# A change to a kernel

A Trainium2 kernel in raw Bass. Each change is traced through the code before it is run; then its result is given, and at the end why.

## The inputs

From the reference program:

~~~python
kernel_name = 'mk_recurrent_d2_jaxref_r8_415e50'
~~~

The reference program's inputs, by name, type and shape:

~~~text
L0_attn_x: float32 [8, 512, 128]
L0_attn_Wg: float32 [128, 128]
L0_attn_bg: float32 [128]
L0_attn_Wv: float32 [128, 128]
L0_attn_bv: float32 [128]
L0_attn_Wd: float32 [128, 128]
L0_attn_bd: float32 [128]
L0_ffn_macro_w: float32 [128, 4]
L0_ffn_micro_w: float32 [4, 128, 2]
L0_ffn_gate_w: float32 [8, 128, 256]
L0_ffn_up_w: float32 [8, 128, 256]
L0_ffn_down_w: float32 [8, 256, 128]
L1_attn_Wq: float32 [128, 128]
L1_attn_bq: float32 [128]
L1_attn_Wk: float32 [128, 128]
L1_attn_bk: float32 [128]
L1_attn_Wv: float32 [128, 128]
L1_attn_bv: float32 [128]
L1_attn_Wo: float32 [128, 128]
L1_attn_bo: float32 [128]
L1_ffn_gate_w: float32 [8, 128]
L1_ffn_w1: float32 [8, 128, 128]
L1_ffn_w2: float32 [8, 128, 128]
L1_ffn_w3: float32 [8, 128, 128]
L1_ffn_w1s: float32 [1, 128, 128]
L1_ffn_w2s: float32 [1, 128, 128]
L1_ffn_w3s: float32 [1, 128, 128]
~~~

## The kernel

This version passes the check below. Parts that the changes do not touch are left out, as marked.

~~~python
import math
from contextlib import ExitStack
import concourse.bass as bass
from concourse import mybir
ALU = mybir.AluOpType
ACT = mybir.ActivationFunctionType
AX_X = mybir.AxisListType.X
F32 = mybir.dt.float32
I32 = mybir.dt.int32
U32 = mybir.dt.uint32
F32R = mybir.dt.float32r
P = 128
SEQS = 8
TPS = 4
SEQ = TPS * P
TILES = SEQS * TPS
PARTS = 2
PSEQ = (3, 5)
PT = tuple(n * TPS for n in PSEQ)
P0 = (0, PT[0])
# ... lines 21 to 23 left out
FULL = PT[0] - GROUPS + 1
FT = TILES + GROUPS - 1
SORTED = FT
ROWS_AT = FULL
Y_FIRST = PT[0] + GROUPS
Y_TILES = (0, Y_FIRST, SORTED)
ZEROED = SORTED + SORTED % 2
STEPS = 11
ROW = P + EPG + 1
HC = EPG * F0 // P
E1 = 8
TOPK1 = 2
PAIRS = E1 // 2
W13 = 2 * E1 * P
W13S = W13 + 2 * P
UNITS = E1 + 1
SLOTS = 2 * UNITS
GU0 = EPG * F0
D0 = HC * P
NR = GROUPS + GROUPS * EPG
PART2 = ((0, 1), (2, 3), (4, 5), (6, 7))
PARTS2 = len(PART2)
PT2 = TPS * max(map(len, PART2))
TILES2 = tuple(TOPK1 * TPS * len(p) + E1 - 1 for p in PART2)
QUAD = 4
QUADS2 = tuple(-(-n // QUAD) for n in TILES2)
ROOM2 = QUAD * max(QUADS2)
PIECES2 = tuple(-(-n // (2 * QUAD)) for n in TILES2)
GY_AT = (20, 23, 27)
TURN_AT = (24, 27, 33)
EARLY = len(GY_AT)
LG_AT, COUNT_AT, PLACE_AT, ROWS_AT2 = 29, 30, 31, 32
XN_BANKS = (6, 5, 4, 6, 5, 6, 5, 6)
PLACE_BANKS = (3, 7)
ON_DVE = (1, 2)
LATE = 2
TURN_AFTER = (2, 4)
WARM = 8
REC_BANKS = (SEQS - LATE) * (6,) + LATE * (5,)
GATE, TURNED, HIDDEN, DOWN, BX, BY, BZ = 0, 2, 3, 4, 5, 6, 7
CHUNK = TPS // 2
MASK = 3 * P
GABS = 4
MAIN = (6 * [None] + [("q", 0, i) for i in range(QUADS2[0])] + [("q", 1, i) for i in range(QUADS2[1])]
        + [("s", k, 0) for k in (0, 1)] + [("q", 2, i) for i in range(QUADS2[2])] + [("q", 3, i) for i in range(QUADS2[3])]
        + [("s", k, 0) for k in range(2, SEQS)] + 3 * [None])
UNITS = [u for u in MAIN if u]
QUAD_UNITS = [u for u in UNITS if u[0] == "q"]
ATT_AT = tuple(3 * k for k in range(SEQS))
GATED_AT = (None, None, None, 1, 2, 3, 8, 9)
TURNED_AT = (None, None, None, 2, 4, 5, 12, 14)
# ... lines 75 to 80 stand in the diff
MAGIC = float(1 << 23)
C_ID, C_LOWER, C_CAUSAL, C_ONES = (i * P for i in range(4))
C_FALL = C_CAUSAL + SEQ
C_TILE = C_FALL + E1
C_BEFORE = C_TILE + FT
CONSTS = C_BEFORE + E1 * E1
def gated_recurrent_moe_two_layers(
    nc, x, consts, router0, attn0_w, attn0_b, gate_up0, down0,
    attn1_w, attn1_b, wo1, bo1, w13, w2, out,
):
    ctx = ExitStack()
    with ctx:
        def sb(name, shape, dt=F32):
            return ctx.enter_context(nc.sbuf_tensor(name, shape, dt))
        def sem(name):
            return ctx.enter_context(nc.semaphore(name))
        sorted_rows = nc.dram_tensor("sorted_rows", [ZEROED * P, ROW], F32, kind="Internal").ap()
        home_y = nc.dram_tensor("home_y", [(TILES + SORTED) * P + 1, P], F32, kind="Internal").ap()
        x_t = x.rearrange("b (t p) d -> b p t d", p=P)
        out_t = out.rearrange("b (t p) d -> b p t d", p=P)
        rows_t = sorted_rows.rearrange("(n p) c -> p n c", p=P)
        y_t = home_y[1:TILES * P + 1].rearrange("(b t p) d -> b p t d", p=P, t=TPS)
        pairs_x = [nc.dram_tensor(f"pairs_x{p}", [ROOM2 * P, P], F32, kind="Internal").ap() for p in range(PARTS2)]
        pairs_y = [nc.dram_tensor(f"pairs_y{p}", [n * P, P], F32, kind="Internal").ap() for p, n in enumerate(TILES2)]
        px_t = [d.rearrange("(n p) c -> p n c", p=P) for d in pairs_x]
        py_t = [d.rearrange("(n p) c -> p n c", p=P) for d in pairs_y]
        ps = ctx.enter_context(nc.psum_tensor("ps", [P, 8, 512], F32))
        cst = sb("cst", [P, CONSTS])
        ident = cst[:, C_ID:C_ID + P]
        lower = cst[:, C_LOWER:C_LOWER + P]
        ones = cst[:, C_ONES:C_ONES + P]
        fall = cst[:, C_FALL:C_FALL + E1]
        r0 = sb("r0", [P, NR])
        a0w = sb("a0w", [P, 3 * P])
        a0b = sb("a0b", [P, 3])
        a0bh = sb("a0bh", [P, 3])
        w0d = sb("w0d", [P, GROUPS * D0])
        a1w = sb("a1w", [P, 3 * P])
        a1b = sb("a1b", [P, 3])
        a1bn = sb("a1bn", [P, 2])
        wo = sb("wo", [P, P])
        bo = sb("bo", [P, P])
        w2s = sb("w2s", [P, (E1 + 1) * P])
        vg_w = sb("vg_w", [P, P + E1])
        bv_wo = sb("bv_wo", [P, P])
        bv_cols = sb("bv_cols", [P, P])
# ... lines 127 to 132 left out
        rows = sorted_sb[:, ROWS_AT:ROWS_AT + TILES, :]
# ... lines 134 to 145 left out
        most = max(PT)
# ... lines 147 to 203 left out
        score2 = sb("score2", [P, TOPK1, TILES])
        slot2_f = sb("slot2_f", [P, TOPK1, PT2])
        slot2 = sb("slot2", [P, TOPK1, TILES], U32)
        past2 = sb("past2", [1, ROOM2, E1 - 1])
        step2 = sb("step2", [1, 2, E1 - 1])
        expert_f = sb("expert_f", [1, ROOM2])
        expert = sb("expert", [1, PARTS2, 2, ROOM2], I32)
        rows2 = sb("rows2", [P, TPS, TOPK1, P])
        def in_one_place(earlier, last):
            def size(buffers):
                return sum(-(-4 * math.prod(shape[1:]) // 32) * 32 for _, shape, _ in buffers)
            short = max(map(size, earlier)) - size(last)
            if short > 0:
                last = last + [(last[0][0] + "_rest", [P, short // 4], F32)]
            old = []
            for buffers in earlier:
                with ExitStack() as place:
                    old += [place.enter_context(nc.sbuf_tensor(*b)) for b in buffers]
            new = [sb(*b) for b in last]
            return old + (new[:-1] if short > 0 else new)
        w0_raw, w0_rest, rows3456 = in_one_place(
            [[("w0_raw", [P, GROUPS * 2 * GU0], F32)], [("w0_rest", [P, GROUPS * 2 * GU0], F32R)]],
            [("rows3456", [P, 4, TPS, TOPK1, P], F32)])
        w0_round, xT, sgq, hq, hT, exp_qk, zf = in_one_place(
            [[("w0_round", [P, GROUPS * 2 * GU0], F32R)]],
            [("xT", [P, 2, SEQ], F32), ("sgq", [P, QUAD, P], F32), ("hq", [P, QUAD, P], F32), ("hT", [P, SEQ], F32),
             ("exp_qk", [P, 2, SEQ], F32), ("zf", [P, TPS, P], F32)])
        w13s = sb("w13s", [P, W13S])
        sg0 = sb("sg0", [P, 2, 512])
        td, scan, xs_even = in_one_place(
            [[("td", [P, 2, SEQ], F32), ("scan", [P, 2, SEQ], F32)]], [("xs_even", [P, max(TILES2), P], F32)])
        h0 = sb("h0", [P, 2, 512])
        h0T = sb("h0T", [P, 2, 512])
        sorted_flat = sorted_sb[:, :, :].rearrange("p n c -> p (n c)")
        xs_odd = sorted_flat[:, 0:max(TILES2) * P].rearrange("p (n d) -> p n d", d=P)
        xs = [xs_odd if p % 2 else xs_even for p in range(PARTS2)]
        gab = ([w0d[:, 2 * SEQ * i:2 * SEQ * (i + 1)].rearrange("p (r t d) -> p r t d", r=2, d=P) for i in range(2)]
               + [sorted_flat[:, max(TILES2) * P + 2 * SEQ * i:max(TILES2) * P + 2 * SEQ * (i + 1)]
                  .rearrange("p (r t d) -> p r t d", r=2, d=P) for i in range(2)])
        tg_rows, tv_rows = (b[:, :, :].rearrange("p a (t r d) -> p (a t) r d", r=TOPK1, d=P) for b in (tg, tv))
        rsrc = [tg_rows, tv_rows, rows2[:, :, :, :]] + [rows3456[:, i, :, :, :] for i in range(4)] + [tg_rows]
        names = """dummy_set warm ident_in consts_in attn0_in attn1_in experts0_in down0_in experts1_in zeroed zero_tile pool_const
            chain vars rstd_at rstds normed_act normed_dve turned xnT_ready routed scored
            counted placed tot_out slots_ready group_ready bias0_ready bias1_ready
            rec_mm rec_act rec_keep rec_x rec_scan rec_turned rec_out fused fused_out
            w0_rounded w0_split f_turned f_xT f_xr f_gate f_up f_sg f_h f_hT f_hTs f_down f_y
            c_gy c_ga c_var c_rstd c_xn c_turned c_xT c_logits c_lg c_lgm c_exp c_rows c_const
            counted2 placed2 tot2_out slots2_ready expert_ready zeroed2 w2_in
            c_q c_k c_relu c_expq c_f c_v c_vo c_a c_at c_keys c_keys_out c_state c_state_out c_num c_s1
            q_turned q_xT q_hturned q_hT m_gate q_y m_sg m_h m_down m_y c_z c_zs m_xo homes""".split()
        s = {n: sem(n) for n in names}
        x_in = [sem(f"x_in{q}") for q in range(SEQS)]
        sorted_in = [sem(f"sorted_in{h}") for h in range(PARTS)]
        y_home = [sem(f"y_home{h}") for h in range(PARTS)]
        scattered2 = [sem(f"scattered2_{p}") for p in range(PARTS2)]
        pairs_in = [[sem(f"pairs_in{p}_{i}") for i in range(PIECES2[p])] for p in range(PARTS2)]
        pairs_stored = [sem(f"pairs_stored{p}") for p in range(PARTS2)]
        gathered2 = [sem(f"gathered2_{k}") for k in range(SEQS)]
        gathered = [sem(f"gathered{q}") for q in range(SEQS)]
        o_stored = sem("o_stored")
        def wait(eng, name, value):
            if not (isinstance(value, int) and value <= 0):
                eng.wait_ge(s[name] if isinstance(name, str) else name, value)
        scattered = [sem(f"scattered{h}") for h in range(PARTS)]
        def part_of(q):
            return 0 if q < PSEQ[0] else 1
        def normed_by(eng, q):
            if q in ON_DVE:
                eng.wait_ge(s["normed_dve"], ON_DVE.index(q) + 1)
            else:
                eng.wait_ge(s["normed_act"], q + 1 - sum(d < q for d in ON_DVE))
        def seq_of(tiles, q):
            return tiles[:, bass.ds(q * TPS, TPS), :]
        def tile_at(tiles, n):
            return tiles[:, bass.ds(n, 1), :].rearrange("p o c -> p (o c)")
        def part2_of(k):
            return next(p for p, ks in enumerate(PART2) if k in ks)
        def tiles2_of(p):
            return slice(TPS * PART2[p][0], TPS * (PART2[p][-1] + 1))
        def xnT_of(k):
            return xnT[:, k * SEQ:(k + 1) * SEQ]
        def quads_until(p, i):
            return next(q for q, u in enumerate(QUAD_UNITS) if u == ("q", p, i)) + 1
        def unit_no(u):
            return UNITS.index(u)
        def tiles_in(u):
            return min(QUAD, TILES2[u[1]] - QUAD * u[2]) if u[0] == "q" else TPS
        block = ctx.enter_context(nc.Block())
        @block.sync
        def _(sp):
            def load_x(q):
                sp.dma_start(xa[:, TPS * q:TPS * (q + 1), :], x_t[q]).then_inc(x_in[q], 16)
            load_x(0)
            load_x(1)
            sp.dma_start(ident, consts[:, C_ID:C_ID + P]).then_inc(s["ident_in"], 16)
            sp.dma_start(r0[:, :], router0).then_inc(s["ident_in"], 16)
            load_x(2)
            load_x(3)
            sp.dma_start(cst[:, C_LOWER:CONSTS], consts[:, C_LOWER:CONSTS]).then_inc(s["consts_in"], 16)
            load_x(4)
            sp.dma_start(a0w[:, :], attn0_w).then_inc(s["attn0_in"], 16)
            sp.dma_start(a0b[:, :], attn0_b).then_inc(s["attn0_in"], 16)
            load_x(5)
            load_x(6)
            load_x(7)
            sp.wait_ge(s["zero_tile"], 1)
            sp.dma_start(sorted_rows.rearrange("(p n r) c -> p n (r c)", p=P, r=2),
                         zero_rows[:, :].unsqueeze(1).broadcast_to([P, ZEROED // 2, 2 * ROW])).then_inc(s["zeroed"], 16)
            for to, src in ((a1w, attn1_w), (a1b, attn1_b), (wo, wo1), (bo, bo1)):
                sp.dma_start(to[:, :], src).then_inc(s["attn1_in"], 16)
            sp.dma_start(w0_raw[:, :], gate_up0).then_inc(s["experts0_in"], 16)
            sp.dma_start(w0d[:, :], down0).then_inc(s["down0_in"], 16)
            sp.dma_start(vg_w[:, P:P + E1], w13[:, W13S:]).then_inc(s["experts1_in"], 16)
            sp.dma_start(w13s[:, :], w13[:, 0:W13S]).then_inc(s["experts1_in"], 16)
            sp.dma_start(w2s[:, :], w2).then_inc(s["experts1_in"], 16)
            for h, n in enumerate((slice(0, FULL), slice(FULL, SORTED))):
                sp.wait_ge(scattered[h], 16 * PT[h])
                sp.dma_start(sorted_sb[:, n, :], rows_t[:, n, :]).then_inc(sorted_in[h], 16)
            def load_y(b):
                for h in range(part_of(b) + 1):
                    sp.wait_ge(y_home[h], 16 * (Y_TILES[h + 1] - Y_TILES[h]))
                sp.dma_start(seq_of(ya, b), y_t[b]).then_inc(gathered[b], 16)
            def load_pairs(p):
                sp.wait_ge(scattered2[p], 16 * TOPK1 * TPS * len(PART2[p]))
                if p == 0:
                    sp.wait_ge(s["rec_turned"], SEQS)
                if p > 1:
                    sp.wait_ge(pairs_stored[p - 2], 32)
                for i in range(PIECES2[p]):
                    n = slice(2 * QUAD * i, min(2 * QUAD * (i + 1), TILES2[p]))
                    sp.dma_start(xs[p][:, n, :], px_t[p][:, n, :]).then_inc(pairs_in[p][i], 16)
            def store_pairs(p):
                middle = QUADS2[p] // 2
                for stop, n in ((middle, slice(0, QUAD * middle)), (QUADS2[p], slice(QUAD * middle, TILES2[p]))):
                    sp.wait_ge(s["q_y"], quads_until(p, stop - 1))
                    sp.dma_start(py_t[p][:, n, :], xs[p][:, n, :]).then_inc(pairs_stored[p], 16)
            def store_out(j):
                sp.wait_ge(s["m_xo"], j + 1)
                sp.dma_start(out_t[j], xa[:, TPS * j:TPS * (j + 1), :]).then_inc(o_stored, 16)
            for p in range(PARTS2):
                sp.dma_start(pairs_x[p].rearrange("(p n r) c -> p n (r c)", p=P, r=2),
                             zero_rows[:, 0:2 * P].unsqueeze(1).broadcast_to([P, ROOM2 // 2, 2 * P])).then_inc(s["zeroed2"], 16)
            for b in range(SEQS):
                load_y(b)
            load_pairs(0)
            load_pairs(1)
            store_pairs(0)
            load_pairs(2)
            store_pairs(1)
            store_out(0)
            store_out(1)
            load_pairs(3)
            store_pairs(2)
            store_pairs(3)
            for j in range(2, SEQS):
                store_out(j)
            sp.wait_ge(o_stored, 16 * SEQS)
        @block.gpsimd
        def _(pool):
            pool.memset(minus_half[:, :], -0.5).then_inc(s["pool_const"], 1)
            pool.memset(zero_rows[:, :], 0.0).then_inc(s["zero_tile"], 1)
            pool.memset(vo[:, :, P:P + 1], 1.0).then_inc(s["pool_const"], 1)
            pool.memset(half[:, :], 0.5).then_inc(s["pool_const"], 1)
            pool.memset(step_by[:, :], float(D0)).then_inc(s["pool_const"], 1)
            pool.wait_ge(s["pool_const"], 4)
            pool.memset(step_by[:, GROUPS - 1:2 * GROUPS:GROUPS], float(D0 * (1 - GROUPS))).then_inc(s["pool_const"], 1)
            for q in range(SEQS):
                pool.wait_ge(s["vars"], q + 1)
                part = slice(q * TPS, (q + 1) * TPS)
                pool.tensor_tensor(rstd[:, part], var[:, part], minus_half[:, :], ALU.pow).then_inc(s["rstd_at"], 1)
                pool.wait_ge(s["rstd_at"], q + 1)
                pool.tensor_tensor(nmr[:, part], nmr[:, part], rstd[:, part], ALU.mult).then_inc(s["rstds"], 1)
            pool.wait_ge(s["zeroed"], 16)
            def scatter(h):
# ... lines 378 to 384 stand in the diff
            scatter(0)
            scatter(1)
            def bring_home(n):
                pool.wait_ge(s["homes"], 1 if n < FULL else PARTS)
                pool.wait_ge(s["f_y"], n + 1)
                pool.indirect_dma_start(
                    home_y, bass.IndirectOffsetOnAxis(ap=home[:, n:n + 1], axis=0),
                    sorted_sb[:, n, 0:P], None).then_inc(y_home[0 if n < Y_FIRST else 1], 16)
            def scales(k):
                part = slice(k * TPS, (k + 1) * TPS)
                pool.wait_ge(s["c_var"], k + 1)
                pool.tensor_tensor(rstd[:, part], var[:, part], minus_half[:, :], ALU.pow).then_inc(s["c_rstd"], 1)
                pool.wait_ge(s["c_rstd"], 2 * k + 1)
                pool.tensor_tensor(nmr[:, part], nmr[:, part], rstd[:, part], ALU.mult).then_inc(s["c_rstd"], 1)
            def powers(p):
                n = TPS * len(PART2[p])
                pool.wait_ge(s["c_lgm"], p + 1)
                pool.tensor_tensor(e1[:, 0:n, :], euler[:, 0:n * E1].rearrange("p (t e) -> p t e", e=E1),
                                   lg[:, tiles2_of(p), :], ALU.pow).then_inc(s["c_exp"], 1)
            def scatter_pairs(k):
# ... lines 405 to 412 stand in the diff
            def gather_pairs(k):
                p = part2_of(k)
                pool.wait_ge(pairs_stored[p], 32)
# ... lines 416 to 421 stand in the diff
            pool.memset(euler[:, :], math.e).then_inc(s["c_const"], 1)
            pool.memset(again[:, :, :], 1.0).then_inc(s["c_const"], 1)
            pool.wait_ge(s["c_const"], 2)
            pool.memset(again[:, :, 0:1], 0.0).then_inc(s["c_const"], 1)
            pool.memset(step2[:, 0, :], 1.0).then_inc(s["c_const"], 1)
            pool.memset(step2[:, 1, :], float(P)).then_inc(s["c_const"], 1)
            pool.wait_ge(s["c_const"], 5)
            pool.memset(step2[:, 0, 1:E1 - 1:2], float(W13 // PAIRS // P - 1)).then_inc(s["c_const"], 1)
            pool.wait_ge(s["rec_turned"], SEQS)
            pool.wait_ge(s["rec_scan"], SEQS)
            pool.wait_ge(s["zeroed2"], 16 * PARTS2)
            for n in range(SORTED):
                for k in range(EARLY):
                    if n == GY_AT[k] + 1:
                        scales(k)
                if n == LG_AT:
                    powers(0)
                bring_home(n)
            scatter_pairs(0)
            scales(3)
            scatter_pairs(1)
            scales(4)
            scales(5)
            scatter_pairs(2)
            scatter_pairs(3)
            scatter_pairs(4)
            scales(6)
            scatter_pairs(5)
            scales(7)
            gather_pairs(0)
            gather_pairs(1)
            scatter_pairs(6)
            scatter_pairs(7)
            for k in range(2, SEQS):
                gather_pairs(k)
        @block.scalar
        def _(act):
            act.wait_ge(s["dummy_set"], 1)
            nc.scalar.activation(dummy[:, 1:2], dummy[:, 0:1], ACT.Silu).then_inc(s["warm"], 1)
            def normalise(q):
                act.wait_ge(s["rstds"], q + 1)
                for t in range(TPS * q, TPS * (q + 1)):
                    last = nc.scalar.activation(rows[:, t, 0:P], xa[:, t, :], ACT.Identity, bias=nmr[:, t:t + 1],
                                                scale=rstd[:, t:t + 1])
                last.then_inc(s["normed_act"], 1)
            def xnT_out(q):
                act.wait_ge(s["turned"], q + 1)
                nc.scalar.copy(xnT[:, q * SEQ:(q + 1) * SEQ], ps[:, XN_BANKS[q], :]).then_inc(s["xnT_ready"], 1)
            def router_tanh(h):
                act.wait_ge(s["routed"], sum(PSEQ[:h + 1]))
                wait(act, "counted", h)
                nc.scalar.activation(th_r[:, 0:PT[h], :], ps[:, 7, 0:PT[h] * NR].rearrange("p (t r) -> p t r", r=NR),
                                     ACT.Tanh, scale=0.5).then_inc(s["scored"], 1)
            def rec_tanh(q):
                par = q % 2
                act.wait_ge(s["rec_mm"], q + 1)
                wait(act, "rec_scan", q - 1)
# ... lines 479 to 508 left out
            xnT_out(6)
            xnT_out(7)
            router_tanh(1)
            act.wait_ge(s["experts0_in"], 16)
            round_w0(0)
            rec_tanh(1)
            round_w0(1)
            rec_tanh(2)
            rec_out(0)
            round_w0(2)
            rec_tanh(3)
            rec_out(1)
            round_w0(3)
            for q in range(4, SEQS - 1):
                rec_tanh(q)
                rec_out(q - 2)
            def sxT_out(n, par):
                act.wait_ge(s["f_turned"], n + 1)
                nc.scalar.copy(sx_round[:, par, :], ps[:, 7, 0:P]).then_inc(s["f_xT"], 1)
            def gate_silu(n, par):
                act.wait_ge(s["f_gate"], n + 1)
                wait(act, "f_h", n - 1)
                nc.scalar.activation(sg0[:, par, :], ps[:, par, :], ACT.Silu).then_inc(s["f_sg"], 1)
            def h0T_late(n):
                act.wait_ge(s["f_hT"], n + 1)
                nc.scalar.copy(h0T[:, n % 2, :], ps[:, 4, :]).then_inc(s["f_hTs"], 1)
            def result_late(n):
                act.wait_ge(s["f_down"], n + 1)
                bank = LAST_DOWN_BANK if n == SORTED - 1 else 6
                nc.scalar.copy(sorted_sb[:, n, 0:P], ps[:, bank, 0:P]).then_inc(s["f_y"], 1)
            def late_slot(n):
                gate_silu(n, n % 2)
                if n + 1 < SORTED:
                    sxT_out(n + 1, 1 - n % 2)
                if n > 0:
                    h0T_late(n - 1)
                if n > 1:
                    result_late(n - 2)
            def gy_silu(k):
                act.wait_ge(gathered[k], 16)
                wait(act, "c_ga", k - 1)
                nc.scalar.activation(gy[:, k % 2, :, :], seq_of(ya, k), ACT.Silu).then_inc(s["c_gy"], 1)
            def normalised(k, half_no):
                act.wait_ge(s["c_rstd"], 2 * (k + 1))
                if k < 2:
                    act.wait_ge(s["rec_scan"], SEQS)
                elif k in (3, 4, 5, 6):
                    act.wait_ge(s["f_up"], SORTED)
                elif k == SEQS - 1:
                    act.wait_ge(scattered2[0], 16 * TOPK1 * TPS * len(PART2[0]))
                for t in (2 * half_no, 2 * half_no + 1):
                    n = TPS * k + t
                    last = nc.scalar.activation(rsrc[k][:, t, 0, :], xa[:, n, :], ACT.Identity, bias=nmr[:, n:n + 1],
                                                scale=rstd[:, n:n + 1])
                last.then_inc(s["c_xn"], 1)
            def xn1T_out(k, bank):
                act.wait_ge(s["c_turned"], k + 1)
                nc.scalar.copy(xnT_of(k), ps[:, bank, :]).then_inc(s["c_xT"], 1)
            def router_exp(p):
                act.wait_ge(s["c_lgm"], p + 1)
                n = TPS * len(PART2[p])
                nc.scalar.activation(e1[:, 0:n, :], lg[:, tiles2_of(p), :], ACT.Exp).then_inc(s["c_exp"], 1)
            def below_zero(k, i):
                act.wait_ge(s[("c_q", "c_k")[i]], k + 1)
                wait(act, "c_f", 2 * k)
                nc.scalar.activation(exp_qk[:, i, :], ps[:, (BX, BY)[i], :], ACT.Relu, bias=a1bn[:, i:i + 1],
                                     scale=-1.0).then_inc(s["c_relu"], 1)
            def feature_exp(k):
                act.wait_ge(s["c_relu"], 2 * (k + 1))
                nc.scalar.activation(exp_qk[:, :, :], exp_qk[:, :, :], ACT.Exp, scale=-1.0).then_inc(s["c_expq"], 1)
            def keys_out(k):
                act.wait_ge(s["c_keys"], k + 1)
                wait(act, "c_state", k)
                nc.scalar.copy(key_rows[:, :, :], ps[:, BZ, 0:CHUNK * P].rearrange("p (t d) -> p t d", d=P)).then_inc(s["c_keys_out"], 1)
            def state_out(k):
                act.wait_ge(s["c_state"], k + 1)
                wait(act, "c_num", k)
                nc.scalar.copy(state[:, :], ps[:, BZ, 0:P + 1]).then_inc(s["c_state_out"], 1)
            def pairs_turned(q):
                act.wait_ge(s["q_turned"], q + 1)
                n = tiles_in(QUAD_UNITS[q]) * P
                nc.scalar.copy(xT[:, q % 2, 0:n], ps[:, TURNED, 0:n]).then_inc(s["q_xT"], 1)
            def unit_silu(m):
                act.wait_ge(s["m_gate"], m + 1)
                wait(act, "m_h", m)
                n = tiles_in(UNITS[m])
                if UNITS[m][0] == "q":
                    gates = ps[:, GATE:GATE + 2, :].rearrange("p b c -> p (b c)").rearrange("p (t c) -> p t c", c=2 * P)[:, 0:n, 0:P]
                else:
                    gates = ps[:, GATE, :].rearrange("p (t c) -> p t c", c=P)
                nc.scalar.activation(sgq[:, 0:n, :], gates, ACT.Silu).then_inc(s["m_sg"], 1)
            def hidden_turned(q):
                act.wait_ge(s["q_hturned"], q + 1)
                n = tiles_in(QUAD_UNITS[q]) * P
                nc.scalar.copy(hT[:, 0:n], ps[:, HIDDEN, 0:n]).then_inc(s["q_hT"], 1)
            def pairs_result(m):
                _, p, i = UNITS[m]
                n = tiles_in(UNITS[m])
                act.wait_ge(s["m_down"], m + 1)
# ... lines 608 to 633 left out
            for b, unit in enumerate(MAIN):
                before = MAIN[b - 1] if b > 0 else None
                after = MAIN[b + 1] if b + 1 < len(MAIN) else None
                if before and before[0] == "q":
                    hidden_turned(QUAD_UNITS.index(before))
# ... lines 639 to 645 left out
                if after and after[0] == "q":
                    pairs_turned(QUAD_UNITS.index(after))
# ... lines 648 to 663 left out
                for p in range(1, PARTS2):
# ... lines 665 to 670 left out
        def _(pe):
            pe.wait_ge(s["zero_tile"], 1)
            def turn_xn(q):
# ... lines 674 to 676 left out
                for t in range(TPS):
                    last = pe.transpose(ps[:, XN_BANKS[q], t * P:(t + 1) * P], rows[:, TPS * q + t, 0:P], ident)
                last.then_inc(s["turned"], 1)
            def route(q):
                h = part_of(q)
                pe.wait_ge(s["xnT_ready"], q + 1)
                wait(pe, "scored", h)
                for t in range(TPS * q, TPS * (q + 1)):
                    c = (t - P0[h]) * NR
                    last = pe.matmul(ps[:, 7, c:c + NR], xnT[:, t * P:(t + 1) * P], r0[:, :], start=True, stop=True)
                last.then_inc(s["routed"], 1)
            def place(h):
# ... lines 689 to 692 left out
                pe.matmul(ps[:, PLACE_BANKS[h], 0:GROUPS], lower, cum[:, :, PT[h] - 1], start=True, stop=True)
                pe.matmul(ps[:, PLACE_BANKS[h], GROUPS:2 * GROUPS], ones, cum[:, :, PT[h] - 1], start=True, stop=True).then_inc(s["placed"], 1)
            def rec_project(q):
                par = q % 2
                wait(pe, "rec_act", q - 1)
# ... lines 698 to 701 left out
            def rec_turn(q):
                pe.wait_ge(s["rec_scan"], q + 1)
                wait(pe, "rec_out", q)
# ... lines 705 to 707 left out
            def fuse_weights():
                pe.wait_ge(s["attn1_in"], 16 * 4)
                pe.wait_ge(s["bias1_ready"], 1)
                pe.wait_ge(s["tot_out"], PARTS)
# ... lines 712 to 753 left out
            def gate(n, par):
                g = group_of(at_hand[par])
                pe.wait_ge(s["f_xr"], n + 1)
                in_parts(ps[:, par, :], par, bass.ds(g * (2 * GU0 // D0), GU0)).then_inc(s["f_gate"], 1)
            def up(n, par):
                g = group_of(at_hand[par])
                in_parts(ps[:, 2 + par, :], par, bass.ds(g * (2 * GU0 // D0) + GU0, GU0)).then_inc(s["f_up"], 1)
            def down(n, par):
# ... lines 762 to 764 left out
                if bank == 6:
                    wait(pe, "f_y", n)
                for c in range(HC):
                    last = pe.matmul(ps[:, bank, 0:P], h0T[:, par, c * P:(c + 1) * P],
                                     w0d[:, bass.ds(g + c * P, P)], start=(c == 0), stop=(c == HC - 1))
# ... lines 770 to 790 left out
            def turn_xn1(k, bank):
                pe.wait_ge(s["c_xn"], 2 * (k + 1))
                for t in range(TPS):
                    last = pe.transpose(ps[:, bank, t * P:(t + 1) * P], rsrc[k][:, t, 0, :], ident)
# ... lines 795 to 801 left out
            def place2(p, bank):
                n = TPS * len(PART2[p])
# ... lines 804 to 806 left out
            def query(k):
                pe.wait_ge(s["c_xT"], k + 1)
                wait(pe, "c_s1", k)
# ... lines 810 to 817 left out
            def scores(k):
                pe.wait_ge(s["c_f"], 2 * (k + 1))
                for i, bank in enumerate((BX, BY)):
# ... lines 821 to 833 left out
            def attend(k):
                pe.wait_ge(s["c_at"], 2 * (k + 1))
                pe.wait_ge(s["c_state_out"], k + 1)
                for i, bank in enumerate((BX, BY)):
# ... lines 838 to 847 left out
            def experts_of(regs, unit, which):
                _, p, i = unit
                pe.wait_ge(s["expert_ready"], p + 1)
                pe.reg_load(regs, expert[0:1, p, which, QUAD * i:QUAD * (i + 1)])
            def turn_pairs(q):
                _, p, i = QUAD_UNITS[q]
                pe.wait_ge(pairs_in[p][i // 2], 16)
                wait(pe, "q_xT", q)
# ... lines 856 to 858 left out
            def unit_gate(m):
                kind, k, _ = UNITS[m]
                wait(pe, "m_h", m)
                if kind == "q":
                    q = QUAD_UNITS.index(UNITS[m])
                    pe.wait_ge(s["q_xT"], q + 1)
                    for t in range(tiles_in(UNITS[m])):
                        w = pe.snap(at_w13[t], min_val=0, max_val=W13 - 3 * P)
                        o = t % 2 * 2 * P
                        last = pe.matmul(ps[:, GATE + t // 2, o:o + 2 * P].rearrange("p (a c) -> p a c", c=P),
                                         xT[:, q % 2, t * P:(t + 1) * P],
                                         w13s[:, bass.ds(w, 3 * P)].rearrange("p (a c) -> p a c", c=P)[:, 0:3:2, :],
# ... lines 871 to 875 left out
            def turn_hidden(q, m):
                pe.wait_ge(s["m_h"], m + 1)
                wait(pe, "q_hT", q)
# ... lines 879 to 881 left out
            def unit_down(m):
                kind, k, _ = UNITS[m]
                quads = sum(u[0] == "q" for u in UNITS[:m])
                pe.wait_ge(s["q_y"], quads)
                wait(pe, "m_y", m - quads)
# ... lines 887 to 890 left out
                for t in range(tiles_in(UNITS[m])):
                    if kind == "q":
                        w = pe.snap(at_w2[t], min_val=0, max_val=(E1 - 1) * P)
                        last = pe.matmul(ps[:, DOWN, t * P:(t + 1) * P], hT[:, t * P:(t + 1) * P], w2s[:, bass.ds(w, P)],
# ... lines 895 to 914 left out
            for n in range(1, SORTED):
                if n == FULL - 1:
                    pe.wait_ge(s["group_ready"], PARTS)
# ... lines 918 to 952 left out
            for b, unit in enumerate(MAIN):
# ... lines 954 to 968 left out
                if after and after[0] == "q":
                    turn_pairs(QUAD_UNITS.index(after))
# ... lines 971 to 990 left out
                if unit and unit[0] == "q":
                    turn_hidden(QUAD_UNITS.index(unit), unit_no(unit))
                for p in range(1, PARTS2):
# ... lines 994 to 1003 left out
        def _(dve):
# ... lines 1005 to 1022 left out
            def homes():
# ... lines 1024 to 1027 left out
                nc.vector.tensor_copy(rows[:, :, P + EPG], home_f[:, 0:TILES])
                nc.vector.tensor_scalar(away[:, :], home_f[:, :], float(TILES * P), None, ALU.add)
            def homes_of(first, stop):
                came = sorted_sb[:, first:stop, P + EPG]
                to = home_f[:, first:stop]
                link(nc.vector.scalar_tensor_tensor(to, came, 0.0, away[:, first:stop], ALU.is_equal, ALU.mult))
                link(nc.vector.tensor_tensor(to, to, came, ALU.add))
                nc.vector.tensor_copy(home[:, first:stop], to).then_inc(s["homes"], 1)
            def groups(h):
                n = PT[h]
# ... lines 1038 to 1049 left out
            def usable(h):
                n = PT[h]
# ... lines 1052 to 1059 left out
            def weights_of_groups(h):
                n = PT[h]
# ... lines 1062 to 1067 left out
                nc.vector.tensor_reduce(rows[:, P0[h]:P0[h] + n, P:P + EPG], uw[:, 0:n, :, :].rearrange("p t g e -> p t e g"),
# ... lines 1069 to 1106 left out
            def slots(h):
                n = PT[h]
# ... lines 1109 to 1116 left out
                nc.vector.tensor_copy(slot[:, P0[h]:P0[h] + n], slot_f[:, 0:n]).then_inc(s["slots_ready"], 1)
            def groups_of_tiles(first, stop, bounds, weights):
                n = stop - first
                to = [1, n, bounds.shape[1]]
                p = past[0:1, 0:n, 0:bounds.shape[1]]
                link(nc.vector.tensor_tensor(p, cst[0:1, C_TILE + first:C_TILE + stop].unsqueeze(2).broadcast_to(to),
# ... lines 1123 to 1125 left out
                nc.vector.tensor_copy(group[:, first:stop], group_f[:, 0:n]).then_inc(s["group_ready"], 1)
# ... lines 1127 to 1131 left out
            def rec_scan(q):
# ... lines 1133 to 1135 left out
                wait(dve, "rec_turned", q - 1)
# ... lines 1137 to 1143 left out
            def normalise(q):
                dve.wait_ge(s["rstds"], q + 1)
                for t in range(TPS * q, TPS * (q + 1)):
                    last = nc.vector.tensor_scalar(rows[:, t, 0:P], xa[:, t, :], rstd[:, t:t + 1], nmr[:, t:t + 1],
# ... lines 1148 to 1202 left out
            def hidden_late(n):
                par = n % 2
                dve.wait_ge(s["f_sg"], n + 1)
                wait(dve, "f_hT", n - 1)
# ... lines 1207 to 1239 left out
            def below_max(p):
                n = TPS * len(PART2[p])
# ... lines 1242 to 1245 left out
            def ranks(p):
                n = TPS * len(PART2[p])
# ... lines 1248 to 1256 left out
            def counted(p):
                n = TPS * len(PART2[p])
                dve.wait_ge(s["c_const"], 6)
                link(nc.vector.tensor_scalar(both[:, :, :].rearrange("p e t -> p t e"), rank[:, :, :], float(TOPK1), None, ALU.is_lt))
                nc.vector.tensor_tensor_scan(cum2[:, :, :].rearrange("p e t -> p (e t)"), again[:, :, :].rearrange("p e t -> p (e t)"),
                                             both[:, :, :].rearrange("p e t -> p (e t)"), 0.0, ALU.mult, ALU.add).then_inc(s["counted2"], 1)
            def slots_of_pairs(p):
                n = TPS * len(PART2[p])
# ... lines 1265 to 1277 left out
                for r in range(TOPK1):
                    link(nc.vector.scalar_tensor_tensor(chosen[:, 0:n, :], rank[:, 0:n, :], float(r), places, ALU.is_equal, ALU.mult))
                    link(nc.vector.tensor_reduce(slot2_f[:, r, 0:n], chosen[:, 0:n, :], AX_X, ALU.add))
                nc.vector.tensor_copy(slot2[:, :, part], slot2_f[:, :, 0:n]).then_inc(s["slots2_ready"], 1)
# ... lines 1282 to 1293 left out
            def scored(p):
                n = TPS * len(PART2[p])
# ... lines 1296 to 1300 left out
                for r in range(TOPK1):
# ... lines 1302 to 1304 left out
            def rows_of(k):
                dve.wait_ge(s["c_turned"], k + 1)
                by = [score2[:, r, TPS * k:TPS * (k + 1)].unsqueeze(2).broadcast_to([P, TPS, P]) for r in range(TOPK1)]
                link(nc.vector.tensor_tensor(rsrc[k][:, :, 1, :], rsrc[k][:, :, 0, :], by[1], ALU.mult))
                nc.vector.tensor_tensor(rsrc[k][:, :, 0, :], rsrc[k][:, :, 0, :], by[0], ALU.mult).then_inc(s["c_rows"], 1)
# ... lines 1310 to 1339 left out
                    scored(0)
                    rows_of(0)
                if n == ROWS_AT2 + 2:
                    rows_of(1)
                    experts_of_tiles(0)
            lg_out(EARLY - 1, BX)
            def feature(k, i):
                dve.wait_ge(s["c_expq"], k + 1)
                wait(dve, "c_num", k)
                nc.vector.scalar_tensor_tensor((qT, kT)[i][:, :], ps[:, (BX, BY)[i], :], a1b1[:, i:i + 1], exp_qk[:, i, :],
                                               ALU.add, ALU.max).then_inc(s["c_f"], 1)
            def values_out(k):
                dve.wait_ge(s["c_v"], k + 1)
                wait(dve, "c_num", k)
                nc.vector.tensor_tensor(vo[:, :, 0:P], ps[:, BZ, :].rearrange("p (t c) -> p t c", c=P),
                                        bv_wo[:, :].unsqueeze(1).broadcast_to([P, TPS, P]), ALU.add).then_inc(s["c_vo"], 1)
            def masked(k, i):
                dve.wait_ge(s["c_a"], 2 * k + i + 1)
                wait(dve, "c_num", k)
                nc.vector.tensor_tensor(at[:, i, :], ps[:, (BX, BY)[i], 0:MASK], mask[:, :], ALU.mult).then_inc(s["c_at"], 1)
            def attended(k):
                dve.wait_ge(s["c_num"], k + 1)
                for i, bank in enumerate((BX, BY)):
                    last = nc.vector.tensor_scalar(den[:, CHUNK * i:CHUNK * (i + 1)],
                                                   ps[:, bank, 0:CHUNK * (P + 1)].rearrange("p (t c) -> p t c", c=P + 1)[:, :, P],
                                                   ATT_EPS, None, ALU.add)
                link(last)
                link(nc.vector.reciprocal(den[:, :], den[:, :]))
                for t in range(TPS):
                    o = t % CHUNK * (P + 1)
                    last = nc.vector.scalar_tensor_tensor(sT[:, TPS * k + t, :], ps[:, (BX, BY)[t // CHUNK], o:o + P], den[:, t:t + 1],
                                                          bo[:, :], ALU.mult, ALU.add)
                last.then_inc(s["c_s1"], 1)
            def unit_hidden(m):
                kind, k, _ = UNITS[m]
                n = tiles_in(UNITS[m])
                dve.wait_ge(s["m_sg"], m + 1)
                if kind == "q":
                    ups = ps[:, GATE:GATE + 2, :].rearrange("p b c -> p (b c)").rearrange("p (t c) -> p t c", c=2 * P)[:, 0:n, P:2 * P]
                else:
                    ups = ps[:, GATE + 1, :].rearrange("p (t c) -> p t c", c=P)
                quads = sum(u[0] == "q" for u in UNITS[:m])
                wait(dve, "q_hturned", quads)
                if m > 0 and UNITS[m - 1][0] == "s":
                    dve.wait_ge(s["m_down"], m)
                nc.vector.tensor_tensor(hq[:, 0:n, :], sgq[:, 0:n, :], ups, ALU.mult).then_inc(s["m_h"], 1)
            def summed(j):
                m = unit_no(("s", j, 0))
                dve.wait_ge(s["m_down"], m + 1)
                dve.wait_ge(gathered2[j], 16 * TOPK1 * TPS)
                nc.vector.tensor_tensor(zf[:, :, :], ps[:, DOWN, :].rearrange("p (t d) -> p t d", d=P), gab[j % GABS][:, 0, :, :],
                                        ALU.add).then_inc(s["m_y"], 1)
                dve.wait_ge(s["m_y"], j + 1)
                nc.vector.tensor_tensor(zf[:, :, :], zf[:, :, :], gab[j % GABS][:, 1, :, :], ALU.add).then_inc(s["c_z"], 1)
            def finished(j):
                dve.wait_ge(s["c_zs"], j + 1)
                link(nc.vector.tensor_tensor(zf[:, :, :], zf[:, :, :], seq_of(sT, j), ALU.mult))
                ins = nc.vector.tensor_tensor(seq_of(xa, j), seq_of(xa, j), zf[:, :, :], ALU.add)
                ins.then_inc(s["m_xo"], 1)
                dve.wait_ge(s["m_xo"], j + 1)
            for b, unit in enumerate(MAIN):
                before = MAIN[b - 1] if b > 0 else None
                if unit:
                    unit_hidden(unit_no(unit))
                for k in range(SEQS):
                    if b == ATT_AT[k]:
                        values_out(k)
                for k in range(EARLY, SEQS):
                    if b == LOGITS_AT[k]:
                        lg_out(k, BZ)
                for p in range(1, PARTS2):
                    if b == ROUTE_AT[p]:
                        below_max(p)
                        ranks(p)
                        counted(p)
                if before and before[0] == "s":
                    summed(before[1])
                for k in range(SEQS):
                    if b == ATT_AT[k]:
                        feature(k, 0)
                        feature(k, 1)
                    if b == ATT_AT[k] + 1:
                        masked(k, 0)
                        masked(k, 1)
                for k in range(EARLY, SEQS):
                    if b == GATED_AT[k]:
                        gated(k)
                        stats1(k)
                for p in range(1, PARTS2):
                    if b == ROUTE_AT[p] + 1:
                        slots_of_pairs(p)
                        scored(p)
                        for k in PART2[p]:
                            rows_of(k)
                        experts_of_tiles(p)
                if before and before[0] == "s":
                    finished(before[1])
                for k in range(SEQS):
                    if b == ATT_AT[k] + 2:
                        attended(k)
def kernel(**inputs):
# ... lines 1441 to 1454 left out
    def columns(*names):
        return np.stack([f[n] for n in names], axis=1)
    ge = lambda w: w.reshape(GROUPS, EPG, P, F0).transpose(2, 0, 1, 3).reshape(P, GROUPS, EPG * F0)
    down = f["L0_ffn_down_w"].reshape(GROUPS, HC, P, P).transpose(2, 0, 1, 3).reshape(P, GROUPS, -1)
    gate_up0 = cat([ge(f["L0_ffn_gate_w"]), ge(f["L0_ffn_up_w"])], axis=2).reshape(P, -1)
    micro = f["L0_ffn_micro_w"].transpose(1, 0, 2).reshape(P, -1)
    pairs = lambda w: w.reshape(PAIRS, 2, P, P).transpose(2, 0, 1, 3).reshape(P, PAIRS, 2 * P)
    w13 = cat([cat([pairs(f["L1_ffn_w1"]), pairs(f["L1_ffn_w3"])], axis=2).reshape(P, -1),
               f["L1_ffn_w1s"][0], f["L1_ffn_w3s"][0], f["L1_ffn_gate_w"].T], axis=1)
    w2 = cat([f["L1_ffn_w2"].transpose(1, 0, 2).reshape(P, -1), f["L1_ffn_w2s"][0]], axis=1)
    arrays = {
        "x": f["L0_attn_x"],
        "consts": consts,
        "router0": cat([f["L0_ffn_macro_w"], micro], axis=1),
        "attn0_w": cat([f["L0_attn_Wg"].T, f["L0_attn_Wv"].T, f["L0_attn_Wd"].T], axis=1),
# ... lines 1470 to 1472 left out
        "attn1_w": cat([f["L1_attn_Wq"].T, f["L1_attn_Wk"].T, f["L1_attn_Wv"]], axis=1),
# ... lines 1474 to 1489 left out
~~~

## The check

Each version is built for the chip and then run in the instruction-level simulator with its race detector on. The run must end, and the outputs must be finite and agree with the reference within bounds. A version can fail by a data race, a semaphore race, a deadlock, NaN or inf, wrong values, a read of memory that it has not written, or a refusal by the build. The simulator fills memory that was never written with NaN and refuses most reads of bytes that still belong to an earlier tile. The race detector takes semaphore waits and drains, with what follows from them, as order. Queue order serves between TensorE's matmuls and transposes, except in the row-tile case below; on another engine it does not order a compute instruction's write after an earlier compute instruction's read, whatever the distance. It also counts as data races, when nothing orders them, two engines on one PSUM bank and 32-partition quadrant, reads included; two matmuls from different row tiles of one tiling mode into one bank and quadrant; and two Pool instructions in which different Q7 cores both read or both write the same 16 partitions, the cores being counted from each operand's start partition. A wait on an engine's compute instruction covers its earlier compute instructions. Most reads of SBUF or PSUM bytes last written under another tensor's name are refused, padding included.

## Change 1, to the kernel above

~~~diff
--- before.py
+++ after.py
@@ -75,6 +75,7 @@
 LOGITS_AT = (None, None, None, 3, 5, 6, 13, 15)
 ROUTE_AT = (None, 3, 6, 15)
 LAST_DOWN_BANK = 3
+IN_FLIGHT = 2
 LN_EPS = 1e-5
 TOPK_EPS = 1e-9
 ATT_EPS = 1e-6
@@ -378,7 +379,8 @@
                 pool.wait_ge(s["slots_ready"], h + 1)
                 for q in range(PSEQ[0]) if h == 0 else (SEQS - 1,):
                     normed_by(pool, q)
-                for t in range(P0[h], P0[h] + PT[h]):
+                for i, t in enumerate(range(P0[h], P0[h] + PT[h])):
+                    wait(pool, scattered[h], 16 * (i + 1 - IN_FLIGHT))
                     pool.indirect_dma_start(
                         sorted_rows, bass.IndirectOffsetOnAxis(ap=slot[:, t:t + 1], axis=0),
                         rows[:, t, :], None).then_inc(scattered[h], 16)
@@ -405,8 +407,10 @@
                 p = part2_of(k)
                 pool.wait_ge(s["slots2_ready"], p + 1)
                 pool.wait_ge(s["c_rows"], k + 1)
+                first = TOPK1 * TPS * PART2[p].index(k)
                 for t in range(TPS):
                     for r in range(TOPK1):
+                        wait(pool, scattered2[p], 16 * (first + TOPK1 * t + r + 1 - IN_FLIGHT))
                         pool.indirect_dma_start(
                             pairs_x[p], bass.IndirectOffsetOnAxis(ap=slot2[:, r, TPS * k + t:TPS * k + t + 1], axis=0),
                             rsrc[k][:, t, r, :], None).then_inc(scattered2[p], 16)
@@ -416,6 +420,7 @@
                 wait(pool, "c_z", k - GABS + 1)
                 for r in range(TOPK1):
                     for t in range(TPS):
+                        wait(pool, gathered2[k], 16 * (TPS * r + t + 1 - IN_FLIGHT))
                         pool.indirect_dma_start(
                             gab[k % GABS][:, r, t, :], None, pairs_y[p],
                             bass.IndirectOffsetOnAxis(ap=slot2[:, r, TPS * k + t:TPS * k + t + 1], axis=0)).then_inc(gathered2[k], 16)
~~~

### Trace

1. The diff, hunk by hunk.
   - Hunk 1 adds the Python constant `IN_FLIGHT = 2`, with no buffer.
   - Hunk 2, in `scatter(h)`, enumerates the tiles and adds a Pool wait on `scattered[h]` for `16 * (i + 1 - IN_FLIGHT)` before each indirect DMA into `sorted_rows`.
   - Hunk 3, in `scatter_pairs(k)`, adds `first` and a Pool wait on `scattered2[p]` before each indirect DMA into `pairs_x[p]`.
   - Hunk 4, in `gather_pairs(k)`, adds a Pool wait on `gathered2[k]` before each indirect DMA into `gab[k % GABS]`.
   - No tile, bank, shape or operand changes.

2. Are the new names and arguments legal? `wait(eng, name, value)` uses `s[name] if isinstance(name, str) else name`, so a semaphore object is accepted. It skips when `value <= 0`. All values are Python integers. `scattered`, `scattered2` and `gathered2` are lists defined ahead of the block. `PART2[p].index(k)` works because `p = part2_of(k)`. Nothing here can be refused.

3. Can Pool block for ever? In `scatter(0)`, `PT[0]` is 12, so i runs 0 to 11.
   - i=0 gives -16 and i=1 gives 0; both are skipped.
   - i=2 waits 16 with two DMAs issued (total 32). i=6 waits 80 with six issued (96). i=11 waits 160 with eleven issued (176).
   - `scatter(1)` has `PT[1]` = 20; its last wait is 288 with 19 issued (304).

   Every awaited total is covered by DMAs already issued, so no deadlock arises here.

4. The counts in `scatter_pairs`: each k issues 8 DMAs and each p holds two k's.
   - For k=0, `first` = 0: waits run from 16 (third DMA) to 96 (eighth, seven issued, 112).
   - For k=1, `first` = 8: the first DMA waits 16*7 = 112 with 8 issued (128). The last waits 16*14 = 224 with 15 issued (240).

   The order `scatter_pairs(0)`, `(1)`, `(2)` and so on keeps each p's first k ahead of its second. The final 256 matches SP's `16 * TOPK1 * TPS * len(PART2[p])`.

5. The counts in `gather_pairs`: r=0, t=2 waits 16 with two issued; r=1, t=3 waits 96 with seven issued (112). `summed` still waits for 128. These counts are reachable too.

6. What does an added wait mean when it passes? Take `scatter(0)`, i=2. DMA 0 and DMA 1 both carry `.then_inc(scattered[h], 16)` on the same semaphore. Nothing stands between their issues, since i=1 is skipped. Pool then waits for 16 of a possible 32. The Trainium skill's page on DMA says each DMA's 16 is the sum of +1 writes from engines that finish independently, and that with two DMAs in flight on one semaphore a threshold can pass on the later one's increments before the earlier has landed. So 16 can be met by DMA 0, by DMA 1, or by a mixture.

7. Does queue order on Pool settle which increments arrive? Both DMAs come from the one Pool queue. The same page, under two DMAs through the same engine, states that sharing a queue does not order their completion, and that nothing orders DMAs across the 16 engines. No line printed orders DMA 1's increment behind the wait for 16. The ambiguity stands.

8. Does it clear up later in the loop? At i=3 the wait is 32 with three DMAs issued, up to 48. DMA 0 and 1 are not known complete, and DMA 2 can supply part of the 32. Every later trip has the same shape: one more DMA outstanding than the threshold counts. Steps 4 and 5 show it for `scattered2[p]` and `gathered2[k]`.

9. Do the other printed waits on these semaphores have it? SP's `sp.wait_ge(scattered[h], 16 * PT[h])`, its wait for 256 on `scattered2[p]`, ACT's wait for 256 on `scattered2[0]` in `normalised`, and DVE's `16 * TOPK1 * TPS` on `gathered2[j]` each equal the whole sum, so only all increments together meet them. The partial thresholds are new with this change.

10. Is data harmed by an early pass? The new waits guard no buffer reuse: destinations and sources differ per DMA, and consumers keep their full-count waits. Values would come out right, and no new pair of unordered accesses appears.

11. Ranking: no deadlock, build refusal, data race or wrong value follows. The fault is a wait that different increments can meet, first reached at `scatter(0)`, i=2, whatever the timing, since nothing orders the two increments. A semaphore race is forecast.

Verdict before the run: it fails with a semaphore race (chance of passing: 14 in 100).

### Result

The version failed with a semaphore race.

~~~text
SemaphoreRace: Pool (I-211) waits for semaphore $249 scattered0 >= 16, which can be met by Pool (I-205) (incremented it to 16) and also by Pool (I-208) (incremented it to 32): on hardware the wait may pass after either.
~~~

## Trying a fix

Steps 6 to 8 found this fault. I-205 and I-208 are DMAs 0 and 1 of `scatter(0)`, and I-211 is the wait for 16 at i=2. The same slip stands in the `scattered2[p]` and `gathered2[k]` waits. A repair must wait only for every increment issued so far.

~~~diff
--- before.py
+++ after.py
@@ -381,5 +381,5 @@
                     normed_by(pool, q)
                 for i, t in enumerate(range(P0[h], P0[h] + PT[h])):
-                    wait(pool, scattered[h], 16 * (i + 1 - IN_FLIGHT))
+                    wait(pool, scattered[h], 0 if i % IN_FLIGHT else 16 * i)
                     pool.indirect_dma_start(
                         sorted_rows, bass.IndirectOffsetOnAxis(ap=slot[:, t:t + 1], axis=0),
@@ -411,5 +411,5 @@
                 for t in range(TPS):
                     for r in range(TOPK1):
-                        wait(pool, scattered2[p], 16 * (first + TOPK1 * t + r + 1 - IN_FLIGHT))
+                        wait(pool, scattered2[p], 0 if (first + TOPK1 * t + r) % IN_FLIGHT else 16 * (first + TOPK1 * t + r))
                         pool.indirect_dma_start(
                             pairs_x[p], bass.IndirectOffsetOnAxis(ap=slot2[:, r, TPS * k + t:TPS * k + t + 1], axis=0),
@@ -421,5 +421,5 @@
                 for r in range(TOPK1):
                     for t in range(TPS):
-                        wait(pool, gathered2[k], 16 * (TPS * r + t + 1 - IN_FLIGHT))
+                        wait(pool, gathered2[k], 0 if (TPS * r + t) % IN_FLIGHT else 16 * (TPS * r + t))
                         pool.indirect_dma_start(
                             gab[k % GABS][:, r, t, :], None, pairs_y[p],
~~~

Each loop now issues two DMAs and waits at the next even index for the whole issued sum: 32, 64 and so on. The next increments come after that wait, so no other increment can meet it. At most two DMAs per loop stay in flight, and no semaphore is added. Consumers keep their full counts. For k=1 the first wait is 128 with 8 issued, so nothing can block. The left-out lines are the small remaining risk. Chance of passing: 93 in 100.

The patched version passed the check.

The run confirms that all three loops pass the check with waits for whole issued sums; it was not run on a chip. The patch cures the fault: the counted increments are all that exist when a wait is made. It gives up the sliding window, since the third DMA now waits for both earlier ones. The try's sentence that a repair must wait only for every increment issued so far is too strict: a wait may leave out an increment that is ordered after the increments it counts, and separate semaphores for even and odd DMAs would be another way to make each wait definite. Two DMAs is a bound within one loop only: the next `gather_pairs` call starts with its own semaphore. No run tested one hunk alone.

## Why change 1 failed

The deciding rule is that of a wait for at least a count, on a semaphore that only DMAs of +16 raise, as here: an increment that the wait did not count is safe only when it is ordered after the wait, or after the increments that the wait counted. The second DMA's increment was neither. The Trainium skill's DMA page gives the reason: DMAs of one queue finish in no fixed order. Before the change, the printed waits on these semaphores asked for whole sums, which left no increment uncounted.

On a chip the wait could pass early, leaving the two-DMA limit loose. By the printed code no data depends on it, since the consumers wait for full sums; a chip run was not run.

The trace in hindsight. Steps 6 and 7 decided it, and both hold. The message confirms the place that step 11 named. The counts of steps 3 to 5 and 8 recompute correctly.

Step 10 is false where it says "destinations and sources differ per DMA": `rsrc[0]` and `rsrc[7]` are both `tg_rows`, and `gab[k % GABS]` serves eight k from four buffers. Its conclusion holds for another reason: those reuses are guarded by the wait for 256 on `scattered2[0]` in `normalised` and by the `c_z` wait in `gather_pairs`, not by the new waits.

The failing result ends at the first fault, so the same pattern in `scattered2` and `gathered2` was never reported. The patched version mends all three loops together, and its pass does not show that each was refused before.

To carry over. When a change throttles DMAs by waiting on a running count, check that each wait equals the whole sum issued on that semaphore so far, or that every increment it leaves out is ordered after the increments it counts. A smaller threshold with two unordered DMAs in flight can be met by either one, even from a single queue.
